# A change to a kernel

A Trainium2 kernel in Tile for eight cores. Each change is traced through the code before it is run; then its result is given, and at the end why.

## The inputs

From the reference program:

~~~python
kernel_name = 'mk_xattn_ffn_d1_seqx_r8_0a059a'
~~~

The reference program's inputs, by name, type and shape, before any split over the cores:

~~~text
x: bfloat16 [4, 256, 256]
ctx_1024: bfloat16 [4, 256, 128]
L0_xattn_in_proj_w: bfloat16 [256, 128]
L0_xattn_conv_w: bfloat16 [256, 4]
L0_xattn_conv_b: bfloat16 [256]
L0_xattn_x_proj_w: bfloat16 [40, 256]
L0_xattn_dt_proj_w: bfloat16 [256, 8]
L0_xattn_dt_proj_b: bfloat16 [256]
L0_xattn_A_log: bfloat16 [256, 16]
L0_xattn_D: bfloat16 [256]
L0_ffn_Wg: bfloat16 [256, 8]
L0_ffn_w1: bfloat16 [8, 256, 1024]
L0_ffn_w2: bfloat16 [8, 1024, 256]
~~~

## The kernel

This version passes the check below.

~~~python
from concourse import mybir
import concourse.bass as bass
ALU = mybir.AluOpType
ACT = mybir.ActivationFunctionType
ENG = mybir.EngineType
BF = mybir.dt.bfloat16
F32 = mybir.dt.float32
RG = [list(range(8))]
AX = mybir.AxisListType.X
def input_shard_spec():
    batch = ("core_a", "core_b")
    return {
        "x": (batch, None, None),
        "ctx_1024": (batch, None, None),
        "L0_xattn_dt_proj_w": ("hbm", None),
        "L0_xattn_dt_proj_b": ("hbm",),
        "L0_xattn_A_log": ("hbm", None),
        "L0_xattn_D": ("hbm",),
        "L0_ffn_w1": (("core_a", "core_b", "hbm"), None, None),
        "L0_ffn_w2": (("core_a", "core_b", "hbm"), None, None),
    }
NCH = 2
CAP = 320.0
EPS = 1e-5
CHUNKS = [(0, 64, 8), (64, 64, 8), (128, 128, 4)]
GROUPS = [(0, 0), (0, 8), (1, 0), (1, 8), (2, 0), (2, 4), (2, 8), (2, 12)]
def kernel(tc, ins, outs):
    nc = tc.nc
    with tc.sbuf_pool(name="sb", bufs=1) as sb, tc.sbuf_pool(name="wk", bufs=2) as wk, tc.psum_pool(name="ps", bufs=1) as ps:
        ev01 = sb.tile([128, 2, 8, 64], BF, name="ev01")
        ev2 = sb.tile([128, 8, 128], BF, name="ev2")
        widths = [128, 64, 64]
        red = [sb.tile([128, 8, n], BF, name=f"red{i}") for i, n in enumerate(widths)]
        fin = [sb.tile([128, 8, n], BF, name=f"fin{i}") for i, n in enumerate(widths)]
        with tc.collective(replica_groups=RG, shared_outs=[t[:] for t in [ev01, ev2] + red + fin], sems=9) as cc:
            with tc.manual_schedule(engines={ENG.PE, ENG.DVE, ENG.Activation, ENG.Pool, ENG.SP}):
                body(tc, nc, ins, outs[0], sb, wk, ps, cc, ev01, ev2, red, fin)
def body(tc, nc, ins, out, sb, wk, ps, cc, ev01, ev2, red, fin):
    x, ctx = ins["x"], ins["ctx_1024"]
    V, S, T, P = nc.vector, nc.scalar, nc.tensor, nc.gpsimd
    ident = sb.tile([128, 128], BF, name="ident")
    ones = sb.tile([128, 256], BF, name="ones")
    V.memset(ones[:], 1.0)
    P.affine_select(out=ident[:], in_=ones[:, 0:128], compare_op=ALU.is_equal, fill=0.0, base=0, pattern=[[-1, 128]], channel_multiplier=1)
    ctx_sb = sb.tile([128, 2, 128], BF, name="ctx_sb")
    nc.sync.dma_start(out=ctx_sb[:], in_=ctx[0].rearrange("(t p) d -> p t d", p=128))
    ip = sb.tile([128, 2, 128], BF, name="ip")
    nc.scalar.dma_start(out=ip[:], in_=ins["L0_xattn_in_proj_w"].rearrange("(t p) d -> p t d", p=128))
    cw = sb.tile([128, 2, 4], BF, name="cw")
    nc.scalar.dma_start(out=cw[:], in_=ins["L0_xattn_conv_w"].rearrange("(t p) k -> p t k", p=128))
    al = sb.tile([128, 16], BF, name="al")
    nc.sync.dma_start(out=al[:], in_=ins["L0_xattn_A_log"][:, :])
    xf = sb.tile([128, 2, 256], BF, name="xf")
    nc.sync.dma_start(out=xf[:], in_=x[0].rearrange("(t p) d -> p t d", p=128))
    xp = sb.tile([40, 256], BF, name="xp")
    nc.sync.dma_start(out=xp[:], in_=ins["L0_xattn_x_proj_w"][:, :])
    cb = sb.tile([128, 2], BF, name="cb")
    nc.sync.dma_start(out=cb[:], in_=ins["L0_xattn_conv_b"].rearrange("(t p) -> p t", p=128))
    dtw = sb.tile([128, 8], BF, name="dtw")
    nc.sync.dma_start(out=dtw[:], in_=ins["L0_xattn_dt_proj_w"][:, :])
    dtb = sb.tile([128, 1], BF, name="dtb")
    nc.sync.dma_start(out=dtb[:], in_=ins["L0_xattn_dt_proj_b"].rearrange("(p o) -> p o", o=1))
    w1 = sb.tile([128, 2, 1024], BF, name="w1")
    nc.sync.dma_start(out=w1[:], in_=ins["L0_ffn_w1"][0].rearrange("(t p) f -> p t f", p=128))
    dv = sb.tile([128, 1], BF, name="dv")
    nc.sync.dma_start(out=dv[:], in_=ins["L0_xattn_D"].rearrange("(p o) -> p o", o=1))
    wg = sb.tile([128, 2, 8], BF, name="wg")
    nc.sync.dma_start(out=wg[:], in_=ins["L0_ffn_Wg"].rearrange("(t p) k -> p t k", p=128))
    w2 = sb.tile([128, 8, 256], BF, name="w2")
    nc.sync.dma_start(out=w2[:], in_=ins["L0_ffn_w2"][0].rearrange("(t p) d -> p t d", p=128))
    S.preload_act_table_set("natural_log_exp_and_others")
    an = sb.tile([128, 16], BF, name="an")
    S.activation(an[:], al[:], ACT.Exp)
    S.preload_act_table_set("silu_and_others")
    wps = ps.tile([128, 256], F32, name="wps", tag="y", bufs=1)
    def keep_busy(n):
        for _ in range(n):
            T.matmul(wps[:], ones[:, 0:128], ones[:], start=True, stop=True)
    pidt = nc.tensor.partition_id()
    keep_busy(4)
    pid = nc.vector.partition_id()
    cwf = sb.tile([128, 8], F32, name="cwf")
    dg = sb.tile([128, 8, 128], BF, name="dg")
    cen = sb.tile([128, 128], BF, name="cen")
    V.memset(cen[:], 1.0 / 256)
    ncen = sb.tile([128, 128], BF, name="ncen")
    V.memset(ncen[:], -1.0 / 256)
    xin = sb.tile([128, 2, 4 + 256], BF, name="xin")
    V.memset(xin[:, :, 0:4], 0.0)
    wgx = sb.tile([128, 2, 9], BF, name="wgx")
    V.memset(wgx[:], 1.0 / 256)
    epsc = sb.tile([128, 2], F32, name="epsc")
    V.memset(epsc[:, 0:1], EPS)
    V.memset(epsc[:, 1:2], -0.5)
    onesf = sb.tile([128, 4 * NCH], F32, name="onesf")
    V.memset(onesf[:], 1.0)
    zb = sb.tile([128, 248], BF, name="zb")
    P.memset(zb[:], 1.0)
    P.affine_select(out=zb[:], in_=zb[:], compare_op=ALU.is_ge, fill=0.0, base=1920, pattern=[[-16, 248]], channel_multiplier=1)
    P.affine_select(out=zb[:], in_=zb[:], compare_op=ALU.is_ge, fill=0.0, base=15 - 1920, pattern=[[16, 248]], channel_multiplier=-1)
    ust = sb.tile([128, 128], BF, name="ust")
    P.affine_select(out=ust[:], in_=ones[:, 0:128], compare_op=ALU.is_gt, fill=0.0, base=0, pattern=[[1, 128]], channel_multiplier=-1)
    dA, db, hh = [], [], []
    for s, (_, w, _) in enumerate(CHUNKS):
        dA.append(sb.tile([128, 16, w + 2], F32, name=f"dA{s}"))
        db.append(sb.tile([128, 16, w + 2], BF, name=f"db{s}"))
        hh.append(sb.tile([128, 16, w + 2], BF, name=f"hh{s}"))
        P.memset(dA[s][:, :, 0:2], 0.0)
        P.memset(db[s][:, :, 0:2], 0.0)
    sel = sb.tile([128, 128, 16], BF, name="sel")
    selA = sb.tile([128, 128, 16], BF, name="selA")
    idw = ident[:].unsqueeze(2).broadcast_to([128, 128, 16])
    idc = sb.tile([128, 128], BF, name="idc")
    V.tensor_tensor(idc[:], ident[:], cen[:], op=ALU.subtract)
    pt = ps.tile([128, 256], BF, name="pt", tag="pre", bufs=2)
    for t in range(2):
        T.transpose(pt[:, t * 128:(t + 1) * 128], ctx_sb[:, t, :], ident[:])
    cT = sb.tile([128, 256], BF, name="cT")
    V.tensor_copy(cT[:], pt[:])
    pip = ps.tile([128, 256], BF, name="pip", tag="pre", bufs=2)
    for t in range(2):
        T.transpose(pip[:, t * 128:(t + 1) * 128], ip[:, t, :], ident[:])
    V.tensor_copy(cwf[:], cw[:].rearrange("p t k -> p (t k)"))
    ipT = sb.tile([128, 256], BF, name="ipT")
    V.tensor_copy(ipT[:], pip[:])
    keep_busy(1)
    pxi = [ps.tile([128, 256], F32, name=f"pxi{t}", tag="bc", bufs=3) for t in range(2)]
    for t in range(2):
        T.matmul(pxi[t][:], ipT[:, t * 128:(t + 1) * 128], cT[:], start=True, stop=True)
    for i in range(4):
        V.tensor_scalar(dg[:, i, :], ident[:], cwf[:, i:i + 1], None, op0=ALU.mult)
    S.copy(xin[:, 1, 4:], pxi[1][:])
    V.tensor_copy(xin[:, 0, 4:], pxi[0][:])
    for i in range(4, 8):
        V.tensor_scalar(dg[:, i, :], ident[:], cwf[:, i:i + 1], None, op0=ALU.mult)
    px = ps.tile([128, 2, 40], BF, name="px", tag="pre", bufs=2)
    for t in range(2):
        T.transpose(px[:, t, :], xp[:, t * 128:(t + 1) * 128], ident[0:40, 0:40])
    pd = ps.tile([8, 128], BF, name="pd", tag="pre", bufs=2)
    T.transpose(pd[:], dtw[:], ident[:])
    xr = sb.tile([128, 256], BF, name="xr")
    V.tensor_copy(xr[:].unsqueeze(1), xf[:, bass.ds(pid % 2, 1), :])
    st = sb.tile([128, 6], F32, name="st")
    V.bn_stats(st[:], xr[:])
    mv = sb.tile([128, 2], F32, name="mv")
    V.bn_aggr(mv[:], st[:])
    zr = sb.tile([128, 1], F32, name="zr")
    zm = sb.tile([128, 1], F32, name="zm")
    P.tensor_tensor(zr[:], mv[:, 1:2], epsc[:, 0:1], op=ALU.add)
    P.tensor_tensor(zr[:], zr[:], epsc[:, 1:2], op=ALU.pow)
    dtT = sb.tile([8, 128], BF, name="dtT")
    V.tensor_copy(dtT[:], pd[:])
    pu = [ps.tile([128, 256], F32, name=f"pu{t}", tag="out", bufs=2) for t in range(2)]
    u = sb.tile([128, 2, 256], BF, name="u")
    wdt = sb.tile([128, 2, 128], BF, name="wdt")
    sz = sb.tile([128, 256], F32, name="sz")
    xpr = sb.tile([128, 2, 2, 8, 16], BF, name="xpr")
    pdt = ps.tile([128, 2, 128], F32, name="pdt", tag="bc", bufs=3)
    for t in range(2):
        for k in range(4):
            T.matmul(pu[t][:], dg[:, t * 4 + k, :], xin[:, t, k + 1:k + 257], start=(k == 0), stop=(k == 3))
        S.activation(u[:, t, :], pu[t][:], ACT.Silu, bias=cb[:, t:t + 1])
        if t == 0:
            for t_ in range(2):
                T.matmul(pdt[:, t_, :], xp[0:8, t_ * 128:(t_ + 1) * 128], dtT[:], start=True, stop=True)
    V.scalar_tensor_tensor(zm[:], mv[:, 0:1], -1.0, zr[:], op0=ALU.mult, op1=ALU.mult)
    for t in range(2):
        V.tensor_copy(xpr[:, t], px[:, t, 8:40].rearrange("p (j n) -> p j n", j=2).unsqueeze(2).broadcast_to([128, 2, 8, 16]))
    V.tensor_copy(wdt[:], pdt[:])
    S.activation(sz[:], xr[:], ACT.Silu, scale=zr[:], bias=zm[:])
    S.preload_act_table_set("natural_log_exp_and_others")
    V.tensor_tensor(selA[:], idw, an[:].unsqueeze(1).broadcast_to([128, 128, 16]), op=ALU.mult)
    pxt = ps.tile([128, 256], BF, name="pxt", tag="pre", bufs=2)
    for t in range(2):
        T.transpose(pxt[:, t * 128:(t + 1) * 128], xf[:, t, bass.ds((pidt % 2) * 128, 128)], ident[:])
    xT = sb.tile([128, 256], BF, name="xT")
    pdl = ps.tile([128, 256], F32, name="pdl", tag="out", bufs=2)
    for t in range(2):
        T.matmul(pdl[:], wdt[:, t, :], u[:, t, :], start=(t == 0), stop=(t == 1))
    pbc = ps.tile([128, 2, 256], F32, name="pbc", tag="bc", bufs=3)
    for j in range(2):
        for t in range(2):
            T.matmul(pbc[:, j, :], xpr[:, t, j].rearrange("p a n -> p (a n)"), u[:, t, :], start=(t == 0), stop=(t == 1))
    dtbf = sb.tile([128, 1], F32, name="dtbf")
    V.tensor_copy(dtbf[:], dtb[:])
    vb = sb.tile([128, 256], F32, name="vb")
    dl = sb.tile([128, 256], BF, name="dl")
    du = sb.tile([128, 256], BF, name="du")
    uo = sb.tile([128, 256], BF, name="uo")
    bc = sb.tile([128, 2, 256], BF, name="bc")
    def half(c):
        return slice(c * 128, (c + 1) * 128)
    def delta_v(c):
        V.tensor_scalar(vb[:, half(c)], pdl[:, half(c)], dtbf[:], 30.0, op0=ALU.add, op1=ALU.min)
    def delta_s(c):
        S.activation(vb[:, half(c)], vb[:, half(c)], ACT.Exp)
        S.activation(vb[:, half(c)], vb[:, half(c)], ACT.Ln, bias=1.0)
    def delta_u(c):
        V.scalar_tensor_tensor(dl[:, half(c)], pdl[:, half(c)], dtbf[:], vb[:, half(c)], op0=ALU.add, op1=ALU.max)
        V.tensor_tensor(du[:, half(c)], dl[:, half(c)], uo[:, half(c)], op=ALU.mult)
    delta_v(0)
    delta_s(0)
    V.tensor_copy(uo[:].unsqueeze(1), u[:, bass.ds(pid % 2, 1), :])
    V.tensor_copy(bc[:, 0, :], pbc[:, 0, :])
    V.tensor_copy(sel[:], idw)
    keep_busy(2)
    delta_u(0)
    dd = sb.tile([128, 128], BF, name="dd")
    dvf = sb.tile([128, 1], F32, name="dvf")
    x2 = [sb.tile([128, 128], BF, name=f"x2_{c}") for c in range(NCH)]
    pys, hcs, pdus = {}, {}, {}
    def gr(g):
        s, t0 = GROUPS[g]
        l0, w, nt = CHUNKS[s]
        return s, t0, nt, l0, w
    def bc_dA(g):
        s, t0, nt, l0, w = gr(g)
        pdb = ps.tile([128, nt, w], F32, name="pdb", tag="bc", bufs=3)
        for t in range(t0, t0 + nt):
            T.matmul(pdb[:, t - t0, :], selA[:, t * 8:(t + 1) * 8, :].rearrange("p e n -> p (e n)"), dl[:, l0:l0 + w], start=True, stop=True)
        return pdb
    def ex_dA(g, pdb):
        s, t0, nt, l0, w = gr(g)
        S.activation(dA[s][:, t0:t0 + nt, 2:], pdb[:], ACT.Exp, scale=-1.0)
    def bc_du(g):
        s, t0, nt, l0, w = gr(g)
        pdu = ps.tile([128, nt, w], F32, name="pdu", tag="bc", bufs=3)
        for t in range(t0, t0 + nt):
            T.matmul(pdu[:, t - t0, :], sel[:, t * 8:(t + 1) * 8, :].rearrange("p e n -> p (e n)"), du[:, l0:l0 + w], start=True, stop=True)
        pdus[g] = pdu
    def ev_du(g):
        s, t0, nt, l0, w = gr(g)
        d = wk.tile([128, nt, w], BF, name="dub", bufs=3)
        S.copy(d[:], pdus[g][:])
        pdus[g] = d
    def bm(g):
        s, t0, nt, l0, w = gr(g)
        V.tensor_tensor(db[s][:, t0:t0 + nt, 2:], pdus[g][:], bc[:, 0, l0:l0 + w].unsqueeze(1).broadcast_to([128, nt, w]), op=ALU.mult)
    def scan(g):
        s, t0, nt, l0, w = gr(g)
        r = slice(t0, t0 + nt)
        if s:
            wp = CHUNKS[s - 1][1] + 2
            V.tensor_copy(db[s][:, r, 1:2], hh[s - 1][:, r, wp - 1:wp])
        V.tensor_tensor_scan(hh[s][:, r, :].rearrange("p t l -> p (t l)"), dA[s][:, r, :].rearrange("p t l -> p (t l)"), db[s][:, r, :].rearrange("p t l -> p (t l)"), 0.0, ALU.mult, ALU.add)
    def cm(g, eng):
        s, t0, nt, l0, w = gr(g)
        hc = wk.tile([128, nt, w], BF, name="hc", bufs=3)
        eng.tensor_tensor(hc[:], hh[s][:, t0:t0 + nt, 2:], bc[:, 1, l0:l0 + w].unsqueeze(1).broadcast_to([128, nt, w]), op=ALU.mult)
        hcs[g] = hc
    def ysum(g):
        s, t0, nt, l0, w = gr(g)
        if t0 == 0:
            pys[s] = ps.tile([128, w], F32, name="py", tag="y", bufs=1)
            T.matmul(pys[s][:], dd[:], uo[:, l0:l0 + w], start=True, stop=False)
        for t in range(t0, t0 + nt):
            T.matmul(pys[s][:], zb[:, 120 - 8 * t:248 - 8 * t], hcs[g][:, t - t0, :], start=False, stop=(t == 15))
    every = [ev01[:, 0], ev01[:, 1], ev2[:]]
    def finish_x2(s):
        l0, w, _ = CHUNKS[s]
        xs = x2[l0 // 128][:, l0 % 128:l0 % 128 + w]
        ym = wk.tile([128, w], F32, name="ym")
        V.tensor_tensor(ym[:], pys[s][:], sz[:, l0:l0 + w], op=ALU.mult)
        V.tensor_tensor(xs, ym[:], xT[:, l0:l0 + w], op=ALU.add)
        inc = cc.remote_dma_broadcast_einops(every[s], xs, remote_sem=cc.sems[s], repeat="R p f -> S p R f")
        cc.wait_inc(cc.sems[s], inc, acquire=[every[s]])
    w1c = sb.tile([128, 2, 1024], BF, name="w1c")
    def center(t, q):
        pc = ps.tile([128, 512], F32, name="pc", tag="pre", bufs=2)
        T.matmul(pc[:], idc[:], w1[:, t, q * 512:(q + 1) * 512], start=True, stop=False)
        T.matmul(pc[:], ncen[:], w1[:, 1 - t, q * 512:(q + 1) * 512], start=False, stop=True)
        S.copy(w1c[:, t, q * 512:(q + 1) * 512], pc[:])
    hs = [sb.tile([128, 8, 4, 128], BF, name=f"hs{c}") for c in range(NCH)]
    ct = [sb.tile([128, 4, 256], BF, name=f"ct{c}") for c in range(NCH)]
    def rhs(s, t):
        return every[s].rearrange("p (b t) l -> p t b l", t=2)[:, t]
    def relu(dst, src, eng):
        if eng == "A":
            S.activation(dst, src, ACT.Relu)
        else:
            V.tensor_scalar(dst, src, 0.0, None, op0=ALU.max)
    def up01(s, fp, eng="A"):
        ph = ps.tile([128, 2, 4, 64], F32, name="ph", tag="pre", bufs=2)
        for j in range(2):
            f = 2 * fp + j
            for t in range(2):
                T.matmul(ph[:, j], w1c[:, t, f * 128:(f + 1) * 128], rhs(s, t), start=(t == 0), stop=(t == 1))
        relu(hs[0][:, 2 * fp:2 * fp + 2, :, s * 64:(s + 1) * 64], ph[:], eng)
    def up2(f, eng="A"):
        ph = ps.tile([128, 4, 128], F32, name="ph", tag="pre", bufs=2)
        for t in range(2):
            T.matmul(ph[:], w1c[:, t, f * 128:(f + 1) * 128], rhs(2, t), start=(t == 0), stop=(t == 1))
        relu(hs[1][:, f], ph[:], eng)
    def down(c, b, po):
        for f in range(8):
            T.matmul(po[:, b % 2, :], hs[c][:, f, b, :], w2[:, f, :], start=(f == 0), stop=(f == 7))
    maskall = sb.tile([128, 4, NCH], F32, name="maskall")
    gall = sb.tile([128, 4, NCH], F32, name="gall")
    sq01 = sb.tile([128, 8, 128], BF, name="sq01")
    sq2 = sb.tile([128, 8, 128], BF, name="sq2")
    def route(c):
        pr = ps.tile([128, 4, 10], F32, name="pr", tag="y", bufs=1)
        for b in range(4):
            for t in range(2):
                if c:
                    T.matmul(pr[:, b, 0:9], ev2[:, 2 * b + t, :], wgx[:, t, :], start=(t == 0), stop=(t == 1))
                else:
                    for s in range(2):
                        T.matmul(pr[s * 64:(s + 1) * 64, b, 0:9], ev01[:, s, 2 * b + t, :], wgx[:, t, :], start=(t == 0), stop=(t == 1))
            for t in range(2):
                T.matmul(pr[:, b, 9:10], (sq2 if c else sq01)[:, 2 * b + t, :], cen[:, 0:1], start=(t == 0), stop=(t == 1))
        yield
        rt = wk.tile([128, 4, 10], F32, name="rt")
        V.tensor_copy(rt[:], pr[:])
        var = wk.tile([128, 4, 1], F32, name="var")
        V.tensor_tensor(var[:], rt[:, :, 8:9], rt[:, :, 8:9], op=ALU.mult)
        V.tensor_tensor(var[:], rt[:, :, 9:10], var[:], op=ALU.subtract)
        V.tensor_scalar(var[:], var[:], 0.0, EPS, op0=ALU.max, op1=ALU.add)
        yield
        rstd = wk.tile([128, 4, 1], F32, name="rstd")
        S.activation(rstd[:], var[:], ACT.Ln)
        yield
        S.activation(rstd[:], rstd[:], ACT.Exp, scale=-0.5)
        yield
        lg = wk.tile([128, 4, 8], F32, name="lg")
        V.tensor_tensor(lg[:], rt[:, :, 0:8], rstd[:].broadcast_to([128, 4, 8]), op=ALU.mult)
        mx = wk.tile([128, 4, 8], F32, name="mx")
        for b in range(4):
            V.max(mx[:, b, :], lg[:, b, :])
        ex = wk.tile([128, 4, 8], F32, name="ex")
        V.tensor_tensor(ex[:], lg[:], mx[:, :, 0:1].broadcast_to([128, 4, 8]), op=ALU.subtract)
        V.tensor_tensor(maskall[:, :, c:c + 1], lg[:, :, bass.ds(pid, 1)], mx[:, :, 1:2], op=ALU.is_ge)
        yield
        S.activation(ex[:], ex[:], ACT.Exp)
        yield
        sm = wk.tile([128, 4], F32, name="sm")
        V.tensor_reduce(sm[:], ex[:], AX, ALU.add)
        g1 = wk.tile([128, 4, 1], F32, name="g1")
        V.tensor_tensor(g1[:], ex[:, :, bass.ds(pid, 1)], rstd[:], op=ALU.mult)
        V.reciprocal(sm[:], sm[:])
        V.tensor_tensor(g1[:], g1[:], maskall[:, :, c:c + 1], op=ALU.mult)
        V.tensor_tensor(gall[:, :, c:c + 1], g1[:], sm[:].unsqueeze(2), op=ALU.mult)
        yield
    gf = sb.tile([128, 4, NCH], F32, name="gf")
    def capacity():
        mflat = maskall[:].rearrange("p b c -> p (b c)")
        cum = sb.tile([128, 4 * NCH], F32, name="cum")
        V.tensor_tensor_scan(cum[:], onesf[:], mflat, 0.0, ALU.mult, ALU.add)
        mb = sb.tile([128, 4 * NCH], BF, name="mb")
        V.tensor_copy(mb[:], mflat)
        cb2 = sb.tile([128, 4 * NCH], BF, name="cb2")
        V.tensor_tensor(cb2[:], cum[:], mflat, op=ALU.subtract)
        pp = ps.tile([128, 4 * NCH], F32, name="pp", tag="y", bufs=1)
        T.matmul(pp[:], ust[:], mb[:], start=True, stop=False)
        T.matmul(pp[:], ones[:, 0:128], cb2[:], start=False, stop=True)
        V.scalar_tensor_tensor(gf[:].rearrange("p b c -> p (b c)"), pp[:], CAP, gall[:].rearrange("p b c -> p (b c)"), op0=ALU.is_lt, op1=ALU.mult)
    b0 = bc_dA(0)
    ex_dA(0, b0)
    bc_du(0)
    b1 = bc_dA(1)
    ex_dA(1, b1)
    bm(0)
    V.tensor_copy(bc[:, 1, :], pbc[:, 1, :])
    bc_du(1)
    bm(1)
    b2 = bc_dA(2)
    ex_dA(2, b2)
    scan(0)
    bc_du(2)
    V.tensor_copy(dvf[:], dv[:])
    V.tensor_scalar(dd[:], ident[:], dvf[:], None, op0=ALU.mult)
    V.tensor_copy(xT[:], pxt[:])
    center(0, 0)
    cm(0, P)
    scan(1)
    b3 = bc_dA(3)
    ex_dA(3, b3)
    center(1, 0)
    ysum(0)
    cm(1, V)
    bm(2)
    center(0, 1)
    ysum(1)
    finish_x2(0)
    center(1, 1)
    bc_du(3)
    pg = ps.tile([128, 2, 8], F32, name="pg", tag="pre", bufs=2)
    for t in range(2):
        T.matmul(pg[:, t, :], idc[:], wg[:, t, :], start=True, stop=False)
        T.matmul(pg[:, t, :], ncen[:], wg[:, 1 - t, :], start=False, stop=True)
    S.copy(wgx[:, :, 0:8], pg[:])
    delta_v(1)
    delta_s(1)
    scan(2)
    cm(2, P)
    delta_u(1)
    bm(3)
    scan(3)
    up01(0, 0)
    b4 = bc_dA(4)
    ex_dA(4, b4)
    bc_du(4)
    up01(0, 1)
    up01(0, 2)
    ysum(2)
    bc5 = bc_dA(5)
    cm(3, V)
    bm(4)
    up01(0, 3)
    ex_dA(5, bc5)
    ysum(3)
    finish_x2(1)
    P.tensor_tensor(sq01[:, :, 0:64], ev01[:, 0], ev01[:, 0], op=ALU.mult)
    scan(4)
    cm(4, P)
    bc_du(5)
    ev_du(5)
    bm(5)
    scan(5)
    P.tensor_tensor(sq01[:, :, 64:128], ev01[:, 1], ev01[:, 1], op=ALU.mult)
    b6 = bc_dA(6)
    ex_dA(6, b6)
    bc_du(6)
    ev_du(6)
    bm(6)
    cm(5, P)
    up01(1, 0)
    up01(1, 1)
    r0 = route(0)
    next(r0)
    b7 = bc_dA(7)
    ex_dA(7, b7)
    bc_du(7)
    scan(6)
    cm(6, P)
    next(r0)
    next(r0)
    ysum(4)
    up01(1, 2)
    next(r0)
    bm(7)
    scan(7)
    up01(1, 3)
    ysum(5)
    po = ps.tile([128, 2, 256], F32, name="po", tag="out", bufs=2)
    down(0, 0, po)
    ysum(6)
    cm(7, V)
    down(0, 1, po)
    S.copy(ct[0][:, 0:2, :], po[:])
    next(r0)
    next(r0)
    ysum(7)
    finish_x2(2)
    po = ps.tile([128, 2, 256], F32, name="po", tag="out", bufs=2)
    down(0, 2, po)
    down(0, 3, po)
    S.copy(ct[0][:, 2:4, :], po[:])
    next(r0)
    V.tensor_tensor(sq2[:], ev2[:], ev2[:], op=ALU.mult)
    up2(0)
    up2(1)
    r1 = route(1)
    next(r1)
    next(r1)
    up2(2)
    next(r1)
    up2(3)
    next(r1)
    up2(4)
    next(r1)
    up2(5)
    next(r1)
    up2(6)
    next(r1)
    up2(7)
    cs = [sb.tile([128, 8, 128], BF, name=f"cs{c}") for c in range(NCH)]
    NQ = 3
    pieces = [(0, [0, 1, 2, 3]), (1, [0, 1]), (1, [2, 3])]
    def block(i):
        c, bs = pieces[i]
        return cs[c][:, 2 * bs[0]:2 * bs[-1] + 2, :].rearrange("p a d -> p (a d)").rearrange("p (s f) -> p s f", s=8)
    def send(i):
        inc = cc.remote_dma_broadcast_einops(red[i][:], block(i), remote_sem=cc.sems[3 + i], rearrange="R p S f -> S p R f")
        cc.wait_inc(cc.sems[3 + i], inc, acquire=[red[i][:]])
    def gate(c, b, src, eng):
        dst = cs[c][:, 2 * b:2 * b + 2, :].rearrange("p a d -> p (a d)")
        if eng == "A":
            S.activation(dst, src, ACT.Copy, scale=gf[:, b, c:c + 1])
        else:
            V.tensor_scalar(dst, src, gf[:, b, c:c + 1], None, op0=ALU.mult)
    def total(i):
        c, bs = pieces[i]
        n = 32 * len(bs)
        pf = ps.tile([128, n], F32, name="pf", tag="y", bufs=1)
        if len(bs) == 4:
            T.matmul(pf[:], x2[c][:], ident[:], start=True, stop=False)
        else:
            T.matmul(pf[:], ev2[:, bass.ds(pidt // 2 + 2 * bs[0], 1), :].rearrange("p o l -> p (o l)"), ident[:, bass.ds((pidt % 2) * n, n)], start=True, stop=False)
        for r in range(8):
            T.matmul(pf[:], ident[:], red[i][:, r, :], start=False, stop=(r == 7))
        fo = sb.tile([128, n], BF, name=f"fo{i}")
        V.tensor_copy(fo[:], pf[:])
        inc = cc.remote_dma_broadcast_einops(fin[i][:], fo[:], remote_sem=cc.sems[3 + NQ + i], repeat="R p f -> S p R f")
        cc.wait_inc(cc.sems[3 + NQ + i], inc, acquire=[fin[i][:]])
        nc.sync.dma_start(
            out=out[bs[0]:bs[-1] + 1, c * 128:(c + 1) * 128, :].rearrange("b l d -> l b d"),
            in_=fin[i][:].rearrange("p r f -> p (r f)").rearrange("p (b d) -> p b d", d=256),
        )
    po = ps.tile([128, 2, 256], F32, name="po", tag="out", bufs=2)
    down(1, 0, po)
    capacity()
    for b in range(4):
        gate(0, b, ct[0][:, b, :], "V")
    send(0)
    down(1, 1, po)
    gate(1, 0, po[:, 0, :], "V")
    gate(1, 1, po[:, 1, :], "A")
    send(1)
    po = ps.tile([128, 2, 256], F32, name="po", tag="out", bufs=2)
    down(1, 2, po)
    total(0)
    down(1, 3, po)
    gate(1, 2, po[:, 0, :], "V")
    gate(1, 3, po[:, 1, :], "A")
    send(2)
    total(1)
    total(2)
~~~

## The check

Each version is built for the chip and then run in the instruction-level simulator with its race detector on. The run must end, and the outputs must be finite and agree with the reference within bounds. A version can fail by a data race, a semaphore race, a deadlock, NaN or inf, wrong values, a read of memory that it has not written, or a refusal by the build. The simulator fills memory that was never written with NaN and refuses most reads of bytes that still belong to an earlier tile. Tile gives a tile its slot at its first write; tiles of one tag take their slots in the order in which the code first writes them, while other ready work may be reordered; a deadlock over slots is found when the kernel is built.

## Change 1, to the kernel above

~~~diff
--- before.py
+++ after.py
@@ -41,6 +41,8 @@
     ident = sb.tile([128, 128], BF, name="ident")
     ones = sb.tile([128, 256], BF, name="ones")
     V.memset(ones[:], 1.0)
+    ee = sb.tile([128, 16], F32, name="ee")
+    V.memset(ee[:], 2.718281828459045)
     P.affine_select(out=ident[:], in_=ones[:, 0:128], compare_op=ALU.is_equal, fill=0.0, base=0, pattern=[[-1, 128]], channel_multiplier=1)
     ctx_sb = sb.tile([128, 2, 128], BF, name="ctx_sb")
     nc.sync.dma_start(out=ctx_sb[:], in_=ctx[0].rearrange("(t p) d -> p t d", p=128))
@@ -68,9 +70,6 @@
     nc.sync.dma_start(out=wg[:], in_=ins["L0_ffn_Wg"].rearrange("(t p) k -> p t k", p=128))
     w2 = sb.tile([128, 8, 256], BF, name="w2")
     nc.sync.dma_start(out=w2[:], in_=ins["L0_ffn_w2"][0].rearrange("(t p) d -> p t d", p=128))
-    S.preload_act_table_set("natural_log_exp_and_others")
-    an = sb.tile([128, 16], BF, name="an")
-    S.activation(an[:], al[:], ACT.Exp)
     S.preload_act_table_set("silu_and_others")
     wps = ps.tile([128, 256], F32, name="wps", tag="y", bufs=1)
     def keep_busy(n):
@@ -94,6 +93,7 @@
     V.memset(epsc[:, 1:2], -0.5)
     onesf = sb.tile([128, 4 * NCH], F32, name="onesf")
     V.memset(onesf[:], 1.0)
+    an = sb.tile([128, 16], BF, name="an")
     zb = sb.tile([128, 248], BF, name="zb")
     P.memset(zb[:], 1.0)
     P.affine_select(out=zb[:], in_=zb[:], compare_op=ALU.is_ge, fill=0.0, base=1920, pattern=[[-16, 248]], channel_multiplier=1)
@@ -105,13 +105,16 @@
         dA.append(sb.tile([128, 16, w + 2], F32, name=f"dA{s}"))
         db.append(sb.tile([128, 16, w + 2], BF, name=f"db{s}"))
         hh.append(sb.tile([128, 16, w + 2], BF, name=f"hh{s}"))
-        P.memset(dA[s][:, :, 0:2], 0.0)
-        P.memset(db[s][:, :, 0:2], 0.0)
+    P.tensor_tensor(an[:], ee[:], al[:], op=ALU.pow)
     sel = sb.tile([128, 128, 16], BF, name="sel")
     selA = sb.tile([128, 128, 16], BF, name="selA")
     idw = ident[:].unsqueeze(2).broadcast_to([128, 128, 16])
+    for q in range(2):
+        r = slice(64 * q, 64 * q + 64)
+        P.tensor_tensor(selA[:, r], idw[:, r], an[:].unsqueeze(1).broadcast_to([128, 64, 16]), op=ALU.mult)
     idc = sb.tile([128, 128], BF, name="idc")
     V.tensor_tensor(idc[:], ident[:], cen[:], op=ALU.subtract)
+    V.tensor_copy(sel[:, 0:64], idw[:, 0:64])
     pt = ps.tile([128, 256], BF, name="pt", tag="pre", bufs=2)
     for t in range(2):
         T.transpose(pt[:, t * 128:(t + 1) * 128], ctx_sb[:, t, :], ident[:])
@@ -123,21 +126,42 @@
     V.tensor_copy(cwf[:], cw[:].rearrange("p t k -> p (t k)"))
     ipT = sb.tile([128, 256], BF, name="ipT")
     V.tensor_copy(ipT[:], pip[:])
-    keep_busy(1)
+    keep_busy(2)
     pxi = [ps.tile([128, 256], F32, name=f"pxi{t}", tag="bc", bufs=3) for t in range(2)]
     for t in range(2):
         T.matmul(pxi[t][:], ipT[:, t * 128:(t + 1) * 128], cT[:], start=True, stop=True)
     for i in range(4):
         V.tensor_scalar(dg[:, i, :], ident[:], cwf[:, i:i + 1], None, op0=ALU.mult)
+    V.tensor_copy(xin[:, 0, 4:], pxi[0][:])
+    for i in range(4, 6):
+        S.activation(dg[:, i, :], ident[:], ACT.Copy, scale=cwf[:, i:i + 1])
     S.copy(xin[:, 1, 4:], pxi[1][:])
-    V.tensor_copy(xin[:, 0, 4:], pxi[0][:])
-    for i in range(4, 8):
+    for i in range(6, 8):
         V.tensor_scalar(dg[:, i, :], ident[:], cwf[:, i:i + 1], None, op0=ALU.mult)
     px = ps.tile([128, 2, 40], BF, name="px", tag="pre", bufs=2)
     for t in range(2):
         T.transpose(px[:, t, :], xp[:, t * 128:(t + 1) * 128], ident[0:40, 0:40])
     pd = ps.tile([8, 128], BF, name="pd", tag="pre", bufs=2)
     T.transpose(pd[:], dtw[:], ident[:])
+    keep_busy(1)
+    dtT = sb.tile([8, 128], BF, name="dtT")
+    V.tensor_copy(dtT[:], pd[:])
+    pu = [ps.tile([128, 256], F32, name=f"pu{t}", tag="out", bufs=2) for t in range(2)]
+    u = sb.tile([128, 2, 256], BF, name="u")
+    wdt = sb.tile([128, 2, 128], BF, name="wdt")
+    xpr = sb.tile([128, 2, 2, 8, 16], BF, name="xpr")
+    pdt = ps.tile([128, 2, 128], F32, name="pdt", tag="bc", bufs=3)
+    for t in range(2):
+        for k in range(4):
+            T.matmul(pu[t][:], dg[:, t * 4 + k, :], xin[:, t, k + 1:k + 257], start=(k == 0), stop=(k == 3))
+        S.activation(u[:, t, :], pu[t][:], ACT.Silu, bias=cb[:, t:t + 1])
+    for t in range(2):
+        T.matmul(pdt[:, t, :], xp[0:8, t * 128:(t + 1) * 128], dtT[:], start=True, stop=True)
+    S.preload_act_table_set("natural_log_exp_and_others")
+    for t in range(2):
+        V.tensor_copy(xpr[:, t], px[:, t, 8:40].rearrange("p (j n) -> p j n", j=2).unsqueeze(2).broadcast_to([128, 2, 8, 16]))
+    V.tensor_copy(wdt[:], pdt[:])
+    keep_busy(2)
     xr = sb.tile([128, 256], BF, name="xr")
     V.tensor_copy(xr[:].unsqueeze(1), xf[:, bass.ds(pid % 2, 1), :])
     st = sb.tile([128, 6], F32, name="st")
@@ -145,31 +169,8 @@
     mv = sb.tile([128, 2], F32, name="mv")
     V.bn_aggr(mv[:], st[:])
     zr = sb.tile([128, 1], F32, name="zr")
-    zm = sb.tile([128, 1], F32, name="zm")
-    P.tensor_tensor(zr[:], mv[:, 1:2], epsc[:, 0:1], op=ALU.add)
-    P.tensor_tensor(zr[:], zr[:], epsc[:, 1:2], op=ALU.pow)
-    dtT = sb.tile([8, 128], BF, name="dtT")
-    V.tensor_copy(dtT[:], pd[:])
-    pu = [ps.tile([128, 256], F32, name=f"pu{t}", tag="out", bufs=2) for t in range(2)]
-    u = sb.tile([128, 2, 256], BF, name="u")
-    wdt = sb.tile([128, 2, 128], BF, name="wdt")
+    zn = sb.tile([128, 256], F32, name="zn")
     sz = sb.tile([128, 256], F32, name="sz")
-    xpr = sb.tile([128, 2, 2, 8, 16], BF, name="xpr")
-    pdt = ps.tile([128, 2, 128], F32, name="pdt", tag="bc", bufs=3)
-    for t in range(2):
-        for k in range(4):
-            T.matmul(pu[t][:], dg[:, t * 4 + k, :], xin[:, t, k + 1:k + 257], start=(k == 0), stop=(k == 3))
-        S.activation(u[:, t, :], pu[t][:], ACT.Silu, bias=cb[:, t:t + 1])
-        if t == 0:
-            for t_ in range(2):
-                T.matmul(pdt[:, t_, :], xp[0:8, t_ * 128:(t_ + 1) * 128], dtT[:], start=True, stop=True)
-    V.scalar_tensor_tensor(zm[:], mv[:, 0:1], -1.0, zr[:], op0=ALU.mult, op1=ALU.mult)
-    for t in range(2):
-        V.tensor_copy(xpr[:, t], px[:, t, 8:40].rearrange("p (j n) -> p j n", j=2).unsqueeze(2).broadcast_to([128, 2, 8, 16]))
-    V.tensor_copy(wdt[:], pdt[:])
-    S.activation(sz[:], xr[:], ACT.Silu, scale=zr[:], bias=zm[:])
-    S.preload_act_table_set("natural_log_exp_and_others")
-    V.tensor_tensor(selA[:], idw, an[:].unsqueeze(1).broadcast_to([128, 128, 16]), op=ALU.mult)
     pxt = ps.tile([128, 256], BF, name="pxt", tag="pre", bufs=2)
     for t in range(2):
         T.transpose(pxt[:, t * 128:(t + 1) * 128], xf[:, t, bass.ds((pidt % 2) * 128, 128)], ident[:])
@@ -183,6 +184,13 @@
             T.matmul(pbc[:, j, :], xpr[:, t, j].rearrange("p a n -> p (a n)"), u[:, t, :], start=(t == 0), stop=(t == 1))
     dtbf = sb.tile([128, 1], F32, name="dtbf")
     V.tensor_copy(dtbf[:], dtb[:])
+    V.tensor_copy(sel[:, 64:128], idw[:, 64:128])
+    for s in range(3):
+        P.memset(dA[s][:, :, 0:2], 0.0)
+        P.memset(db[s][:, :, 0:2], 0.0)
+    P.tensor_tensor(zr[:], mv[:, 1:2], epsc[:, 0:1], op=ALU.add)
+    P.tensor_tensor(zr[:], zr[:], epsc[:, 1:2], op=ALU.pow)
+    P.tensor_scalar(zn[:], xr[:], mv[:, 0:1], zr[:], op0=ALU.subtract, op1=ALU.mult)
     vb = sb.tile([128, 256], F32, name="vb")
     dl = sb.tile([128, 256], BF, name="dl")
     du = sb.tile([128, 256], BF, name="du")
@@ -202,8 +210,7 @@
     delta_s(0)
     V.tensor_copy(uo[:].unsqueeze(1), u[:, bass.ds(pid % 2, 1), :])
     V.tensor_copy(bc[:, 0, :], pbc[:, 0, :])
-    V.tensor_copy(sel[:], idw)
-    keep_busy(2)
+    keep_busy(4)
     delta_u(0)
     dd = sb.tile([128, 128], BF, name="dd")
     dvf = sb.tile([128, 1], F32, name="dvf")
@@ -360,30 +367,35 @@
     b1 = bc_dA(1)
     ex_dA(1, b1)
     bm(0)
+    scan(0)
+    bc_du(1)
+    b2 = bc_dA(2)
     V.tensor_copy(bc[:, 1, :], pbc[:, 1, :])
-    bc_du(1)
     bm(1)
-    b2 = bc_dA(2)
+    S.activation(sz[:], zn[:], ACT.Exp, scale=-1.0)
+    S.activation(sz[:], sz[:], ACT.Ln, bias=1.0)
+    S.activation(sz[:], sz[:], ACT.Exp, scale=-1.0)
+    bc_du(2)
+    scan(1)
+    cm(0, P)
+    P.tensor_tensor(sz[:], sz[:], zn[:], op=ALU.mult)
     ex_dA(2, b2)
-    scan(0)
-    bc_du(2)
     V.tensor_copy(dvf[:], dv[:])
     V.tensor_scalar(dd[:], ident[:], dvf[:], None, op0=ALU.mult)
     V.tensor_copy(xT[:], pxt[:])
     center(0, 0)
-    cm(0, P)
-    scan(1)
     b3 = bc_dA(3)
     ex_dA(3, b3)
     center(1, 0)
     ysum(0)
     cm(1, V)
     bm(2)
+    keep_busy(1)
+    ysum(1)
+    bc_du(3)
     center(0, 1)
-    ysum(1)
     finish_x2(0)
     center(1, 1)
-    bc_du(3)
     pg = ps.tile([128, 2, 8], F32, name="pg", tag="pre", bufs=2)
     for t in range(2):
         T.matmul(pg[:, t, :], idc[:], wg[:, t, :], start=True, stop=False)
@@ -396,62 +408,62 @@
     delta_u(1)
     bm(3)
     scan(3)
+    P.tensor_tensor(sq01[:, :, 0:64], ev01[:, 0], ev01[:, 0], op=ALU.mult)
     up01(0, 0)
     b4 = bc_dA(4)
     ex_dA(4, b4)
     bc_du(4)
     up01(0, 1)
+    ysum(2)
     up01(0, 2)
-    ysum(2)
-    bc5 = bc_dA(5)
+    b5 = bc_dA(5)
     cm(3, V)
     bm(4)
     up01(0, 3)
-    ex_dA(5, bc5)
+    ex_dA(5, b5)
     ysum(3)
     finish_x2(1)
-    P.tensor_tensor(sq01[:, :, 0:64], ev01[:, 0], ev01[:, 0], op=ALU.mult)
     scan(4)
-    cm(4, P)
     bc_du(5)
     ev_du(5)
     bm(5)
     scan(5)
-    P.tensor_tensor(sq01[:, :, 64:128], ev01[:, 1], ev01[:, 1], op=ALU.mult)
     b6 = bc_dA(6)
     ex_dA(6, b6)
     bc_du(6)
     ev_du(6)
     bm(6)
+    P.tensor_tensor(sq01[:, :, 64:128], ev01[:, 1], ev01[:, 1], op=ALU.mult)
+    cm(4, P)
     cm(5, P)
     up01(1, 0)
     up01(1, 1)
-    r0 = route(0)
-    next(r0)
     b7 = bc_dA(7)
     ex_dA(7, b7)
     bc_du(7)
     scan(6)
     cm(6, P)
-    next(r0)
-    next(r0)
-    ysum(4)
     up01(1, 2)
-    next(r0)
     bm(7)
     scan(7)
     up01(1, 3)
-    ysum(5)
+    r0 = route(0)
+    next(r0)
+    ysum(4)
     po = ps.tile([128, 2, 256], F32, name="po", tag="out", bufs=2)
     down(0, 0, po)
+    ysum(5)
     ysum(6)
     cm(7, V)
+    next(r0)
+    next(r0)
+    ysum(7)
+    finish_x2(2)
     down(0, 1, po)
     S.copy(ct[0][:, 0:2, :], po[:])
     next(r0)
     next(r0)
-    ysum(7)
-    finish_x2(2)
+    next(r0)
     po = ps.tile([128, 2, 256], F32, name="po", tag="out", bufs=2)
     down(0, 2, po)
     down(0, 3, po)
@@ -463,16 +475,16 @@
     r1 = route(1)
     next(r1)
     next(r1)
-    up2(2)
+    up2(2, "V")
     next(r1)
     up2(3)
     next(r1)
+    next(r1)
     up2(4)
     next(r1)
-    up2(5)
+    up2(5, "V")
     next(r1)
     up2(6)
-    next(r1)
     up2(7)
     cs = [sb.tile([128, 8, 128], BF, name=f"cs{c}") for c in range(NCH)]
     NQ = 3
@@ -519,10 +531,10 @@
     send(1)
     po = ps.tile([128, 2, 256], F32, name="po", tag="out", bufs=2)
     down(1, 2, po)
-    total(0)
     down(1, 3, po)
     gate(1, 2, po[:, 0, :], "V")
     gate(1, 3, po[:, 1, :], "A")
     send(2)
+    total(0)
     total(1)
     total(2)
~~~

### Trace

1. Diff, hunk by hunk.
 - Hunk 1: new `ee` [128,16] F32, memset to e on DVE.
 - Hunk 2: drops the Exp of `al` and its table preload.
 - Hunks 3-4: `an` declared later and filled by `P.tensor_tensor(an[:], ee[:], al[:], op=ALU.pow)`. The dA/db pad memsets leave here. `selA` is built on Pool in two halves, and `sel[:, 0:64]` is copied on DVE.
 - Hunk 5: `keep_busy(2)`; two `dg` slices go to ScalarE; `dtT`, `pu`, `pdt`, `u`, `xpr`, `wdt` are regrouped; `keep_busy(1)` and `keep_busy(2)` are added.
 - Hunk 6: `zm`, the Silu of `xr` and the DVE `selA` go; `zn` [128,256] F32 arrives.
 - Hunk 7: second half of `sel`, the pad memsets, `zr` and `zn` on Pool.
 - Hunk 8: `keep_busy(4)`.
 - Hunk 9: scan(0)/scan(1) come earlier; `sz` is built by Exp, Ln, Exp and a Pool multiply; `keep_busy(1)` stands between `ysum(0)` and `ysum(1)`; `bc_du(3)` moves.
 - Hunk 10: `sq01`, `cm(4, P)`, `ysum(2)`, `route(0)` steps, `ysum(4..7)` and `finish_x2(2)` are reordered (tags "y", "out", `hc`).
 - Hunk 11: `up2` relus and `next(r1)` positions.
 - Hunk 12: `total(0)` after `send(2)`.

2. `an` and `selA`. e to the power `al` equals the dropped Exp. `ee` is written by the DVE memset, `al` by its DMA, both before the Pool read; all operands are SBUF, which Pool may access. `selA[:, r]` for q = 0, 1 covers 0-63 and 64-127, all 128 entries. `an` is now written earlier in Pool order than its reads, and all Pool cores serve their own partitions here. This closes.

3. `sel`: halves 0:64 and 64:128 are both written before `bc_du(0)` in the code. The pads `dA[s][:, :, 0:2]` and `db[s][:, :, 0:2]` are still zeroed for s = 0, 1, 2 before the first scan. Closed.

4. Does the new `sz` equal silu? Exp(-zn), Ln(1+.), Exp(-.) gives 1/(1+e^-zn), and Pool multiplies by `zn`. `zn` = (xr - mean)·rstd, from `xr`, `mv` and `zr`, all written earlier. All three functions come from the loaded set that holds exp and ln. A normalised row of 256 values cannot exceed 16 in size, so the Exp stays finite. The first reader is `finish_x2(0)`, later in the code. Closed.

5. `dg` on ScalarE: slices 4, 5 by `S.activation(..., ACT.Copy, scale=cwf...)`, 6, 7 and 0-3 by DVE. All eight are written. `pdt` reads `dtT`, copied before. Closed.

6. Tag "bc", three slots. Sequence: pxi0, pxi1, pdt, pbc, pdb0, pdu0, pdb1, pdu1, pdb2. Does holding `pbc` to `bc[:, 1, :]` block? `ex_dA(0)` frees pdb0 and `bm(0)` frees pdu0; even if pdb1 must take pbc's slot, the copy follows only `bm(0)` and `scan(0)` on DVE, and those need pdb0 and pdu0 alone. No cycle. Closed.

7. Tag "y", one slot: `wps`, `py`, `pr`, `pp`, `pf`. `wps` is one tile, created once by `wps = ps.tile([128, 256], F32, name="wps", tag="y", bufs=1)`, and every `keep_busy` writes that same tile. In the earlier code the last call, `keep_busy(2)`, stands before `delta_u(0)`, so `wps` is done before `ysum(0)`. In the changed code one further call comes later:
 `ysum(0)`, `cm(1, V)`, `bm(2)`, `keep_busy(1)`, `ysum(1)`.
 `ysum(0)` has g = 0, s = 0, t0 = 0, so it runs `pys[s] = ps.tile([128, w], F32, name="py", tag="y", bufs=1)` and writes it with `T.matmul(pys[s][:], dd[:], uo[...], start=True, stop=False)`.

8. Can `py` take the slot? A tile is released after all its accessors. The accessors of `wps` include the matmul of the late `keep_busy(1)`. That matmul is on TensorE, after the `py` matmul. `tc.manual_schedule(engines={ENG.PE, ...})` puts PE in the order written. So the first `py` write waits for the release of `wps`, the release waits for the late matmul, and that matmul stands behind the `py` write on the same engine.

9. Is there a way out? The tag has one slot, and all of "y" 1, "pre" 2, "bc" 3 and "out" 2 makes 8 banks, so no other bank exists. Were the late matmul instead allowed ahead, the PE order would be broken. Were the slot shared, `py`'s partial sum would be overwritten between `ysum(0)` and `ysum(1)`; but the slot rule withholds that. The cycle is closed with no dependence on timing.

10. Same tag, later. New order: `r0 = route(0)`, `next(r0)`, `ysum(4)`, `down(0, 0, po)`, `ysum(5)`, `ysum(6)`, `cm(7, V)`, `next(r0)`. The first `next` writes `pr`. `ysum(4)` has s = 2, t0 = 0, so it needs a new `py` in the one slot, and waits for `V.tensor_copy(rt[:], pr[:])`, which is in the second `next(r0)`. On DVE that copy stands behind `cm(7, V)`.

11. Does `cm(7, V)` need `ysum(4)`? `hc = wk.tile([128, nt, w], BF, name="hc", bufs=3)`: cm(4), cm(5), cm(6) take the three slots, and the fourth, of cm(7), needs one that `ysum(4)`, `ysum(5)` or `ysum(6)` reads. All three sit at or behind `ysum(4)` on PE. So: `ysum(4)` waits for the `pr` copy, the copy is behind `cm(7, V)`, and that waits for `ysum(4)`. In the earlier code the second `next(r0)` came before `ysum(4)`, and the ring was not there. A second cycle.

12. Remaining places. Route(0) is stepped 1 + 2 + 3 + 1 = 7 times and route(1) 2 + 1 + 2 + 1 + 1 = 7, equal to seven yields, so `gall` is complete for both chunks. `sq01` halves each follow the `wait_inc` of their `ev01` half in the code. `total(0)` after `send(2)` keeps its semaphore `cc.sems[6]`. These close.

13. Weighing. Operands look legal, values agree, and sources are written first. Against that stand two slot cycles, both fixed by program order: `wps` against the first `py`, and `pr` against the last `py` through the `hc` slots. The first is met earliest, at `ysum(0)`, on every schedule that keeps the PE order. Slot deadlocks are found when the kernel is built, so the forecast is a deadlock reported at build time, with the late `keep_busy(1)` as its cause.

Verdict before the run: it deadlocks (chance of passing: 3 in 100).

### Result

The version deadlocked.

~~~text
concourse.bass_interp.DeadlockException: Deadlock detected!
Tile py_408 (needed by I-409, InstMatmult from kernel.py::262) is waiting for a slot of tag 'y' of pool 'ps' (bufs=1); all of that tag's slots are held by wps_149.
If the tiles on a line above must be live at the same time, raise bufs= for their tag or give some of them another tag.
Core 0, ins I-410, InstMatmult from kernel.py::264 deadlocked waiting for instruction I-409, InstMatmult from kernel.py::262 to start in instruction I-410
Core 0, ins I-411, InstMatmult from kernel.py::264 deadlocked waiting for instruction I-410, InstMatmult from kernel.py::264 to start in instruction I-411
Core 0, ins I-412, InstMatmult from kernel.py::264 deadlocked waiting for instruction I-411, InstMatmult from kernel.py::264 to start in instruction I-412
Core 0, ins I-421, InstMatmult from kernel.py::77 deadlocked waiting for instruction I-417, InstMatmult from kernel.py::264 to start in instruction I-421
Core 0, ins I-422, InstMatmult from kernel.py::264 deadlocked waiting for instruction I-417, InstMatmult from kernels/tile_own_55
~~~

## Trying a fix

Steps 7 and 8 found it: py_408 of I-409 (ysum(0)) waits for tag 'y', held by wps_149 until the late keep_busy(1). That call must precede ysum(0). Steps 10 and 11 found the hidden ring; the rt copy must precede cm(7, V). The message is cut after I-422.

~~~diff
--- before.py
+++ after.py
@@ -388,8 +388,8 @@
     ex_dA(3, b3)
     center(1, 0)
+    keep_busy(1)
     ysum(0)
     cm(1, V)
     bm(2)
-    keep_busy(1)
     ysum(1)
     bc_du(3)
@@ -450,4 +450,5 @@
     r0 = route(0)
     next(r0)
+    next(r0)
     ysum(4)
     po = ps.tile([128, 2, 256], F32, name="po", tag="out", bufs=2)
@@ -456,5 +457,4 @@
     ysum(6)
     cm(7, V)
-    next(r0)
     next(r0)
     ysum(7)
~~~

The last write of wps now precedes the first py, and the copy of pr now precedes cm(7, V), so ysum(4) gets its slot and frees one of hc. Route(0) is still stepped 1 + 1 + 1 + 3 + 1 = 7 times. The other tags keep their counts. What remains is a fault that the deadlock hid, such as the mixed-dtype pow on Pool or the ScalarE scaling of dg; both look legal. Chance of passing: 85 in 100.

The patched version passed the check.

The patched version passed, so the slot order now closes; it was not run on a chip. The patch cures both rings. It gives up the filler matmul between `ysum(0)` and `ysum(1)`, and puts the `pr` copy and the `var` steps ahead of `cm(7, V)` on VectorE. Neither move was the only way: leaving out the late `keep_busy(1)` would also end the first ring, and a fourth `hc` slot would also end the later one. No run tested either part alone.

## Why change 1 failed

The deciding rule is that Tile frees a tile's slot only after all the tile's accessors, while `tc.manual_schedule` keeps TensorE and VectorE in the written order. Before the change, the last `keep_busy(2)` stood before `delta_u(0)`, ahead of every `py`, and the second `next(r0)` stood before `ysum(4)` and `cm(7, V)`.

On a chip. The build stops while the instructions are being ordered, so no program exists and nothing reaches a chip.

The trace in hindsight. Steps 7 and 8 decided it: one `wps` tile, a late accessor, PE in written order. The message settles the first cycle. The second, in steps 10 and 11, was not run in isolation, and no message names it; it rests on the code. The patched version lacks both, the second because the `pr` copy now stands before `cm(7, V)`.

To carry over. When a read or a write of a tile is added or moved, check whether a newer tile needs that tile's slot, and whether the access can run only after the newer tile's first write. It may stand behind that write on the same in-order engine, or depend on it through other engines and tags. If so, the old tile keeps the slot and neither can go on.
